# A change to a kernel

A Trainium2 kernel in raw Bass. Each change is traced through the code before it is run; then its result is given, and at the end why.

## The inputs

The reference program's inputs, by name, type and shape:

~~~text
L0_attn_x: float32 [2, 2048, 256]
L0_attn_Wq: float32 [256, 2048]
L0_attn_Wk: float32 [256, 2048]
L0_attn_Wv: float32 [256, 2048]
L0_attn_Wo: float32 [2048, 256]
L0_attn_betas: float32 [1, 16, 1, 128]
L0_ffn_gate_w: float32 [32, 256]
L0_ffn_gate_bias: float32 [32]
L0_ffn_w1: float32 [32, 256, 128]
L0_ffn_w2: float32 [32, 128, 256]
L0_ffn_w3: float32 [32, 256, 128]
L0_ffn_shared_gate: float32 [256, 256]
L0_ffn_shared_up: float32 [256, 256]
L0_ffn_shared_down: float32 [256, 256]
~~~

## The kernel

This version passes the check below. Parts that the changes do not touch are left out, as marked.

~~~python
import math
import concourse.bass as bass
from concourse import mybir
from contextlib import ExitStack
fp32 = mybir.dt.float32
fp32r = mybir.dt.float32r
u32 = mybir.dt.uint32
i32 = mybir.dt.int32
ALU = mybir.AluOpType
ACT = mybir.ActivationFunctionType
AX = mybir.AxisListType
B, S, D = 2, 2048, 256
H, DK = 16, 128
SEG = 64
BLK = 2 * SEG
NBLK = S // BLK
NC = D // 128
HG = 4
NG = H // HG
T = HG * B
ZC = DK + 1
E, F, FS = 32, 128, 256
GR, GE = 4, 8
TOPK = 4
N = B * S
PIECES = H
QR = SEG // PIECES
CAP = 2 * (256 * TOPK // E)
ROW = D + E
# ... lines 30 to 42 left out
def link_on(eng, sem, base, noted=None):
    count = [0]
    def link(ins, alone=False):
# ... lines 46 to 51 left out
def layer(nc, ctx, io, scratch, out):
    def sb(name, shape, dt=fp32):
        return ctx.enter_context(nc.sbuf_tensor(name, shape, dt))
    def sem(name):
        return ctx.enter_context(nc.semaphore(name))
# ... lines 57 to 59 left out
    TG = 2
    NTG = NBLK // TG
    FRONT = 4
    PART = (NBLK - 3) * BLK // 2
    RB = 8
    MB = 4
    FC = FS // 128
    QUARTERS = N // QUART
    YB = 4
    NK = NBLK // YB
    NT = NBLK * NG
# ... lines 71 to 75 left out
    WR, WC = 4, 2
    GO, PLACE = [0, 1, 3, 2], [0, 1, 2, 1]
# ... lines 78 to 84 stand in the diff
            size = math.prod(shape[1:])
# ... lines 86 to 95 left out
        w_hi, w_lo = (first.enter_context(nc.sbuf_tensor(name, [128, NG, 3, NC, HG * DK], fp32r))
                      for name in ("w_hi", "w_lo"))
    shared_place = sb("shared_place", [128, 2 * NG * 3 * NC * HG * DK])
    with ExitStack() as first:
        xt_hi, xt_lo = (first.enter_context(nc.sbuf_tensor(name, [128, NC, 2, BLK], fp32r))
                        for name in ("xt_hi", "xt_lo"))
        step_place = first.enter_context(nc.sbuf_tensor("step_place", [128, STEP_PLACE], fp32))
        att_hi, att_lo = (first.enter_context(
            nc.sbuf_tensor(name, [128, PIECES, 3, B * 2 * MR], fp32r)) for name in ("att_hi", "att_lo"))
        wo = first.enter_context(nc.sbuf_tensor("wo", [128, WR, 2, D], fp32r))
        behind = first.enter_context(nc.sbuf_tensor("behind", [128, CAP + 1 + NP], fp32))
    expert_place = sb("expert_place", [128, 2 * NC * 2 * BLK + STEP_PLACE + 6 * PIECES * B * MR * 2
                                       + 2 * WR * D + CAP + 1 + NP])
# ... lines 109 to 114 stand in the diff
    sil = take([128, FC, TG * B * BLK])
    sh = take([128, FC, TG * B * BLK])
    xt = take([128, 5 * TG, NC, B, BLK])
    acc = take([128, NBLK, B, D])
# ... lines 119 to 127 left out
    first_kept = shared_place[:, NG * 3 * NC * HG * DK + PART:NG * 3 * NC * HG * DK + PART + CAP]
    flat_toks = toks[:, :, :].rearrange("p e c -> p (e c)")
    at = 2 * CAP + 2 * BLK
    mid, mid_kept = flat_toks[0:B * E, 0:at], flat_toks[0:B * E, at:at + CAP]
# ... lines 132 to 140 left out
    w2 = we[:, :, EB * NC * 2 * F:EB * (NC * 2 * F + D)].rearrange("p i (e d) -> p i e d", e=EB)
# ... lines 142 to 148 stand in the diff
    pickv = rows_place[0:B * E, at:at + BLK]
# ... lines 150 to 167 left out
    am = [take([128, 2, HG, DK]), take([128, 1, HG, DK])]
# ... lines 169 to 174 stand in the diff
    x_cols = turned[:, :]
    x1t = turned[:, :].rearrange("p (c b t) -> p c b t", c=NC, b=B)
# ... lines 177 to 179 left out
    at = 2 * NC * 2 * BLK + STEP_PLACE
# ... lines 181 to 184 left out
    wo_fourth = expert_place[:, at:at + WR * D]
# ... lines 186 to 192 stand in the diff
    zero = sb("zero", [128, ZEROS])
# ... lines 194 to 207 left out
    wsum = sb("wsum", [128, 3, B])
    desc = sb("desc", [B * E, BLK])
# ... lines 210 to 213 left out
    yt = expert_place[:, 0:NBLK * B * D].rearrange("p (n b d) -> p n b d", n=NBLK, b=B)
    def bank(name):
        return ctx.enter_context(nc.psum_tensor(name, [128, 512], fp32))
    bank_p = [bank("bank_p0"), bank("bank_p1")]
    bank_a, bank_v = bank("bank_a"), bank("bank_v")
# ... lines 219 to 225 left out
    names = ("w_hi_done w_lo_done bt_arrived bt_exp bt_ready bt_stored "
             "rows_arrived ident_ready "
             "gw_arrived gwt_mm gwt_ready const_ready zero_ready zeroed desc_ready "
             "x_arrived xres_arrived x_normed xt_mm xt_hi_ready xt_lo_ready "
# ... lines 230 to 241 stand in the diff
             "wc_ready y_added out_stored").split()
# ... lines 243 to 251 stand in the diff
    FIRST = [[1, 2, 0]] + [[1, 0, 2]] * (NG - 1)
# ... lines 253 to 260 left out
    GATE_STEPS, PICK_STEP, STATS_STEPS, NEWTONS = 20, 15, 5, 3
    LN_STEPS = STATS_STEPS + 3 * NEWTONS
# ... lines 263 to 279 stand in the diff
        return [t[:, :, PLACE[n % NG], :].rearrange("p a (b s m) -> p b s a m", b=B, s=2)[:, :, seg, :, :]
# ... lines 281 to 283 left out
    def _(sp):
        def load_w(g):
            for m in FIRST[g]:
                if g:
                    sp.wait_ge(w_arrived[m], 16 * g)
                w = io[("Wq", "Wk", "Wv")[m]].rearrange("(c p) n -> p c n", p=128)
                sp.dma_start(w_land[:, g, m, :, :], w[:, :, GO[g] * HG * DK:(GO[g] + 1) * HG * DK]
                             ).then_inc(w_arrived[m], 16)
        def load_betas(n):
            if n:
                sp.wait_ge(s["vb_ready"], 2 * n)
            g = n % NG
# ... lines 296 to 320 stand in the diff
            for q in range(4):
                b, part = divmod(q, 2)
                at = b * S + part * PART
                sp.dma_start(first_picks[q * E:(q + 1) * E, :], scratch["picks"][:, at:at + PART]
                             ).then_inc(s["picks_arrived"], 16)
        def body(blk, first, last):
# ... lines 327 to 329 left out
# ... lines 330 to 342 stand in the diff
# ... lines 343 to 363 left out
# ... lines 364 to 369 stand in the diff
# ... lines 370 to 383 left out
        def load_res(half):
# ... lines 385 to 391 stand in the diff
            for b, g, seg, p in parts():
# ... lines 393 to 409 stand in the diff
            sp.wait_ge(s["pickv_ready"], blk + 1)
            for b in range(B):
                at = b * S + (blk - 1) * BLK
# ... lines 413 to 419 left out
        def load_batch(i):
            e = slice(i * EB, (i + 1) * EB)
            for which, n in enumerate(("w1", "w3")):
                sp.dma_start(w13[:, i, :, :, which, :].rearrange("p e c f -> p (e c) f"),
                             io[n][e].rearrange("e (c p) f -> p (e c) f", p=128)
                             ).then_inc(we_arrived[i], 16)
            sp.dma_start(w2[:, i, :, :], io["w2"][e].rearrange("e p d -> p e d")
                         ).then_inc(we_arrived[i], 16)
# ... lines 428 to 434 stand in the diff
                sp.dma_start(t[:, :, :], io[n].rearrange("(c p) f -> p c f", p=128)
                             ).then_inc(s2["shared_arrived"], 16)
            load_columns(0)
            load_columns(1)
        def more_columns():
            sp.wait_ge(s["v_mm"], 2 * (NT - NG + 3))
            load_columns(2)
# ... lines 442 to 487 stand in the diff
# ... lines 488 to 500 left out
        for half in range(2):
            rows = ROWS[half]
            nc.gpsimd.affine_select(out=mask[rows, :], in_=mask[rows, :], compare_op=ALU.is_ge,
                                    fill=MASKED, base=0, pattern=[[-1, SEG]],
# ... lines 505 to 512 stand in the diff
# ... lines 513 to 525 left out
        nc.gpsimd.iota(junk[:, :], pattern=[[0, NB], [128, 2]], base=N, channel_multiplier=1,
                       allow_small_or_imprecise_dtypes=True).then_inc(s2["id_ready"], 1)
        nc.gpsimd.memset(first_half[:, :], 0.0).then_inc(s2["id_ready"], 1)
        pool.wait_ge(s2["id_ready"], 2)
        nc.gpsimd.memset(first_half[HALF[0], :], 1.0).then_inc(s2["id_ready"], 1)
        nc.gpsimd.iota(spare[:, :], pattern=[[1, CAP]], base=0, channel_multiplier=0,
# ... lines 532 to 547 stand in the diff
                hi, lo, copy = att_parts(n, seg)
                nc.gpsimd.tensor_tensor(lo, copy, hi.bitcast(fp32), ALU.subtract
                                        ).then_inc(s["att_split"], 1)
        def load_wo(k):
# ... lines 552 to 561 stand in the diff
                n = blk * NG + g
                nxt = not (last and g == NG - 1)
                pool.wait_ge(s["s_max"], n + 1)
                nc.gpsimd.tensor_tensor(sm[:, :, :], sm[:, :, :],
                                        smx[:, :].unsqueeze(2).to_broadcast([128, T, SEG]),
                                        ALU.subtract).then_inc(s["s_shifted"], 1)
                if n >= 2:
# ... lines 569 to 581 stand in the diff
                    for seg in range(2):
                        values_kept(n + 1, seg)
                    for seg in range(2):
# ... lines 585 to 599 stand in the diff
# ... lines 600 to 634 left out
    def _(act):
# ... lines 636 to 682 left out
        def read_out(n, seg):
# ... lines 684 to 693 left out
            ins.then_inc(s["am_ready"], 1)
        def attended(n):
            blk, g = divmod(n, NG)
            half = 2 * blk - (2, 1, 1, 0)[g]
# ... lines 698 to 704 stand in the diff
                got = seg_bank[seg][:, :].rearrange("p (b a m) -> p b a m", b=B, a=PIECES)
# ... lines 706 to 717 stand in the diff
# ... lines 718 to 724 left out
        nc.scalar.activation(gwt[:, :, :], bank_s[:, 0:NC * E], ACT.Copy
# ... lines 726 to 731 stand in the diff
        for i in range(1, 3):
# ... lines 733 to 739 stand in the diff
                n = blk * NG + g
                nxt = not (last and g == NG - 1)
# ... lines 742 to 754 left out
# ... lines 755 to 763 stand in the diff
                if g == 3 and not first:
# ... lines 765 to 783 left out
        def logits_exp(blk):
            act.wait_ge(s["lg_mm"], blk)
            nc.scalar.activation(eg[:, :, :], bank_a[:, 0:B * E], ACT.Exp, scale=-1.0
                                 ).then_inc(s["lg_exp"], 1)
        def side_x1t(blk):
            act.wait_ge(s["x1t_mm"], blk)
            act.wait_ge(s["xt_lo_ready"], min(blk + 2, NBLK))
            if blk > NBLK - 2:
                act.wait_ge(s["x1t_stored"], 16 * (blk - 1))
                act.wait_ge(s["lg_mm"], blk - 1)
            nc.scalar.activation(turned[:, :], bank_a[:, :], ACT.Copy).then_inc(s["x1t_ready"], 1)
        def shared_silu(g, fc):
            act.wait_ge(s2["g_mm"], FC * g + fc + 1)
            if g:
                act.wait_ge(s2["sh_ready"], FC * (g - 1) + fc + 1)
            nc.scalar.activation(sil[:, fc, :], bank_g[fc][:, :], ACT.Silu
# ... lines 800 to 815 stand in the diff
# ... lines 816 to 847 left out
# ... lines 848 to 854 stand in the diff
# ... lines 855 to 914 left out
        def delta(n, seg, more=True):
# ... lines 916 to 956 left out
        def out_add(k, bank=bank_v):
# ... lines 958 to 964 left out
            nc.vector.tensor_tensor(rows, rows, bank[:, 0:D], ALU.add).then_inc(s["out_added"], 1)
        def x1_rows(blk):
            return [x_half[(2 * (blk - 1) + f) % 3] for f in range(2)]
        def x1_stats(blk):
            dve.wait_ge(s["out_added"], 2 * QS * blk if blk < NBLK else SLOTS - QS + 1)
            norm_stats(ln_x1, x1_rows(blk), "ln2_step", (blk - 1) * LN_STEPS)
        def x1_newton(blk, first_round, rounds):
# ... lines 972 to 980 stand in the diff
            return link_on(dve, s["gate_step"], (blk - 1) * GATE_STEPS + before, s["dve_noted"])
# ... lines 982 to 1017 left out
        def gate_picks(blk):
# ... lines 1019 to 1023 left out
# ... lines 1024 to 1035 stand in the diff
            dve.wait_ge(s["pickt_mm"], blk)
            dve.wait_ge(s["desc_ready"], B + blk - 1)
            if NBLK - 2 <= blk < NBLK:
                at = 2 * CAP + (blk - NBLK + 2) * BLK
# ... lines 1040 to 1063 left out
        done_rounds = [0]
        def earliest(count):
            for _ in range(count):
                first_earliest(done_rounds[0])
                done_rounds[0] += 1
# ... lines 1069 to 1083 left out
        for seg in range(2):
# ... lines 1085 to 1095 left out
        def shared_mul(g, fc):
            dve.wait_ge(s2["sil_ready"], FC * g + fc + 1)
            dve.wait_ge(s2["u_mm"], FC * g + fc + 1)
            if g:
                dve.wait_ge(s2["d_mm"], TG * g)
            nc.vector.tensor_tensor(sh[:, fc, :], sil[:, fc, :], bank_u[fc][:, :], ALU.mult
                                    ).then_inc(s2["sh_ready"], 1)
# ... lines 1103 to 1105 left out
            nc.vector.tensor_tensor(a, a, bank_d[k][:, :], ALU.add).then_inc(s2["acc_ready"], 1)
        link = link_on(dve, s2["top_step"], 0)
        def top8(out, values, r):
            link(nc.vector.max(out[:, 8 * r:8 * r + 8], values))
            link(nc.vector.match_replace(out=values, in_to_replace=out[:, 8 * r:8 * r + 8],
                                         in_values=values, imm_value=-1.0))
        dve.wait_ge(s["const_ready"], 3)
        dve.wait_ge(s["bt_stored"], 32)
        def body(blk, first, last):
            for g in range(NG):
# ... lines 1116 to 1147 left out
                    x1_newton(blk, 2, 1)
# ... lines 1149 to 1155 stand in the diff
                state(n, g, 0)
# ... lines 1157 to 1189 left out
                    x1_newton(blk, 0, 1)
# ... lines 1191 to 1197 stand in the diff
                    state_last(n, g, 1)
                    state(n, g, 1)
        def gate(blk):
# ... lines 1201 to 1205 left out
            gate_picks(blk)
# ... lines 1207 to 1223 stand in the diff
        rows = x_half[(2 * NBLK - 1) % 3]
        nc.vector.tensor_tensor(rows, rows, bank_v[:, 0:D], ALU.add).then_inc(s["out_added"], 1)
        x1_stats(NBLK)
# ... lines 1227 to 1239 stand in the diff
                                        mid_kept[b * E:(b + 1) * E, :])
# ... lines 1241 to 1251 stand in the diff
                shared_mul(2, 0)
# ... lines 1253 to 1320 left out
        for i in range(NP + 3):
# ... lines 1322 to 1333 left out
            if i < NP:
                if i % 2 == 0:
                    same_tokens(i // 2)
# ... lines 1337 to 1344 stand in the diff
            nc.vector.tensor_tensor(a, a, y, ALU.add).then_inc(s2["y_added"], 1)
# ... lines 1346 to 1363 left out
    def _(pe):
        mm = nc.tensor.matmul
        def x_transposes(bank=bank_a):
# ... lines 1367 to 1461 left out
        def attended_transposes(n):
            for seg in range(2):
                pe.wait_ge(s["att_summed"], 2 * n + seg + 1)
                if seg and n >= 2:
                    pe.wait_ge(s["out_added"], 2 * n - 2)
                out = seg_bank[seg][:, :].rearrange("p (b a j q) -> p b a j q", b=B, j=HG, q=QR)
                t = am[0][:, n % 2] if seg == 0 else am[1][:, 0]
                for j in range(HG):
                    ins = nc.tensor.transpose(out[:, :, :, j, :], t[:, j, :], by_piece[seg][:, :])
                ins.then_inc(s["att_mm"], 1)
        def probability_transposes(n):
            pe.wait_ge(s["p_ready"], n + 1)
            for j in range(HG):
                ins = nc.tensor.transpose(
                    bank_s[:, j * BLK:(j + 1) * BLK],
# ... lines 1477 to 1500 stand in the diff
            for b in range(B):
                for c in range(NC):
                    ins = mm(bank_a[:, b * E:(b + 1) * E], x1t[:, c, b, :], gwt[:, c, :],
                             start=c == 0, stop=c == NC - 1)
            ins.then_inc(s["lg_mm"], 1)
        def pick_transposes(blk):
            pe.wait_ge(s["gate_step"], GATE_STEPS * (blk - 1) + PICK_STEP)
            nc.tensor.transpose(bank_a[0:B * E, 0:BLK], pick[:, :, :].rearrange("p b e -> p (b e)"),
                                ident[:, :]).then_inc(s["pickt_mm"], 1)
# ... lines 1510 to 1527 left out
        for seg in range(2):
# ... lines 1529 to 1537 left out
        def shared_half(g, fc, which):
            w, bank_w, done = ((sg, bank_g, "g_mm"), (su, bank_u, "u_mm"))[which]
            if g:
                pe.wait_ge(s2["sil_ready"] if which == 0 else s2["sh_ready"], FC * (g - 1) + fc + 1)
            x = xt[:, TG * XSLOT[g]:TG * XSLOT[g] + TG]
            for c in range(NC):
                ins = mm(bank_w[fc][:, :], w[:, c, fc * 128:(fc + 1) * 128],
                         x[:, :, c, :, :].rearrange("p n b t -> p n (b t)"),
                         start=c == 0, stop=c == NC - 1)
# ... lines 1547 to 1553 stand in the diff
            pe.wait_ge(s2["sh_ready"], FC * g + FC)
            for k in range(TG):
                if g:
                    pe.wait_ge(s2["acc_ready"], TG * (g - 1) + k + 1)
                for b in range(B):
                    for fc in range(FC):
                        col = (k * B + b) * BLK
                        ins = mm(bank_d[k][:, b * D:(b + 1) * D], sh[:, fc, col:col + BLK],
                                 sd[:, fc, :], start=fc == 0, stop=fc == FC - 1)
                ins.then_inc(s2["d_mm"], 1)
# ... lines 1564 to 1616 left out
        def body(blk, first, last):
            for g in range(NG):
# ... lines 1619 to 1622 left out
                if nxt:
# ... lines 1624 to 1627 left out
                    for h in range(2):
                        pe.wait_ge(s["ksig_ready"], 2 * n + h + 1)
                        project_t(h, gn, 1).then_inc(s["k_mm"], 1)
                        if h == 0 and n >= 3:
                            pe.wait_ge(s["att_summed"], 2 * n)
                            project_out(2 * n - 5)
                else:
# ... lines 1635 to 1642 stand in the diff
# ... lines 1643 to 1689 left out
# ... lines 1690 to 1720 stand in the diff
# ... lines 1721 to 1746 left out
def build(nc, args, out):
    io = dict(zip(("x", "Wq", "Wk", "Wv", "Wo", "betas", "gate_w", "gate_bias", "w1", "w2", "w3",
                   "shared_gate", "shared_up", "shared_down"), args))
    scratch = {
        "x1": nc.dram_tensor("x1_rows", (NBLK, 128, B * D), fp32).ap(),
        "x1t": nc.dram_tensor("x1_normed_t", (NBLK, 128, NC * B * BLK), fp32).ap(),
        "rows": nc.dram_tensor("expert_rows", (N + CAP, ROW), fp32).ap(),
        "picks": nc.dram_tensor("picks", (E, N), fp32).ap(),
        "wo": nc.dram_tensor("wo_parts", (128, H, 2, D), fp32r).ap(),
# ... lines 1756 to 1787 left out
~~~

## The check

Each version is built for the chip and then run in the instruction-level simulator with its race detector on. The run must end, and the outputs must be finite and agree with the reference within bounds. A version can fail by a data race, a semaphore race, a deadlock, NaN or inf, wrong values, a read of memory that it has not written, or a refusal by the build. The simulator fills memory that was never written with NaN and refuses most reads of bytes that still belong to an earlier tile.

## Change 1, to the kernel above

~~~diff
--- before.py
+++ after.py
@@ -78,7 +78,6 @@
     MR = HG * QR
     QS = PIECES // WR
     SLOTS = 2 * NBLK * QS
-    MID_THEN = 3
     def carve(region):
         at = [0]
         def take(shape, dt=fp32):
@@ -109,6 +108,9 @@
     w_land = shared_place[:, NG * 3 * NC * HG * DK:].rearrange(
         "p (g m c n) -> p g m c n", g=NG, m=3, c=NC)
     take = carve(shared_place)
+    ACC_LAST = 2 * NC * FS + FC * D + 2 * FC * TG * B * BLK + 5 * TG * NC * B * BLK + (NBLK - YB) * B * D
+    MERGES = ACC_LAST + YB * B * D + E * CAP
+    ROWS_IN = MERGES + MB * 3 * 128 + 4 * D
     sg = take([128, NC, FS])
     su = take([128, NC, FS])
     sd = take([128, FC, D])
@@ -142,7 +144,8 @@
     take = carve(step_place)
     rows_place = sb("rows_place", [128, 3 * D + B * ROW + BLK + 3 * B * E])
     x_half = [rows_place[:, i * D:(i + 1) * D] for i in range(3)]
-    xrow = rows_place[:, 3 * D:3 * D + B * ROW].rearrange("p (b d) -> p b d", b=B)
+    xrow = rows_place[:, 3 * D:3 * D + 2 * D].rearrange("p (f d) -> p f d", f=2)
+    xw = rows_place[:, 5 * D:5 * D + B * E].rearrange("p (b e) -> p b e", b=B)
     gw, betas = rows_place[0:E, 0:D], rows_place[0:H, D:D + DK]
     bt = rows_place[0:H, D + DK:D + 2 * DK], rows_place[0:H, D + 2 * DK:D + 3 * DK]
     at = 3 * D + B * ROW
@@ -169,6 +172,7 @@
     rd = take([128, 2, 2 * HG])
     mask = take([128, SEG])
     ident = sb("ident", [128, 128])
+    by_half = ident[:, :].rearrange("p (g u i) -> p u g i", g=2, u=2 * B)
     by_piece = [take([128, 128]) for i in range(2)]
     turned = sb("turned", [128, NC * B * BLK])
     x_in = turned[:, :].rearrange("p (b d) -> p b d", b=B)
@@ -186,7 +190,15 @@
     wo_more = att_lo[:, :, :, :].rearrange("p a g m -> p (a g m)")
     wo_raw = [wo_land[:, i * WR * D:(i + 1) * WR * D] for i in range(3)] + [
         wo_fourth]
-    wo_parts = [wo[:, :, :, :], wo_more[:, WR * D:3 * WR * D].rearrange("p (i w d) -> p i w d", i=WR, w=2)]
+    def pieces(t):
+        return t.rearrange("p (i w d) -> p i w d", i=WR, w=2)
+    size = 2 * WR * D
+    wo_parts = [wo[:, :, :, :], pieces(wo_more[:, WR * D:3 * WR * D]),
+                pieces(att_hi[:, :, :, :].rearrange("p a g m -> p (a g m)")[:, 0:size]), wo[:, :, :, :]]
+    last_hi, last_lo = (t[:, :, :, :, :].rearrange("p g m c n -> p (g m c n)") for t in (w_hi, w_lo))
+    at = NG * 3 * NC * HG * DK
+    wo_last = [pieces(last_hi[:, at - size:at])] + [
+        pieces(last_lo[:, i - at:i - at + size]) for i in (ACC_LAST, MERGES, ROWS_IN)]
     ln_x, ln_x1 = [{part: sb(f"{part}_{of}", [128, B] + width) for part, width in
                     (("st", [6]), ("mv", [2]), ("v", []), ("rs", []), ("a", []), ("b", []))}
                    for of in ("x", "x1")]
@@ -230,12 +242,12 @@
              "q_mm k_mm v_mm s_mm kt_mm pt_mm numk_mm numq_mm upd_mm av_mm att_mm "
              "q_raw q_parts q_sig k_raw k_parts k_sig v_ready vb_ready vo_ready ksig_ready "
              "s_masked s_max s_shifted s_exp s_inv p_ready pt_ready "
-             "rdk_ready rdq_ready mem3_ready wo_used wo_moved wo_split att_split out_added x_turned dl_ready am_ready mem_ready att_summed att_ready "
+             "rdk_ready rdq_ready mem3_ready wo_used wo_moved wo_split weights_stored att_split out_added x_turned dl_ready am_ready mem_ready att_summed att_ready "
              "x1_normed x1_stored x1t_mm x1t_ready x1t_stored lg_mm lg_exp "
              "row_stored pickt_mm pickv_ready pickv_stored picks_arrived list_step lists_kept ln1_step ln2_step gate_step "
              "dve_noted").split()
     s = {n: sem(n) for n in names}
-    names2 = ("last_row_stored shared_arrived id_ready "
+    names2 = ("last_moved shared_arrived id_ready "
              "top_step sel_mm idx_ready toks_stored toks_arrived ident_kept merge_ready hits_ready "
              "target_step out_idx_ready g_mm u_mm sil_ready sh_ready d_mm acc_ready "
              "added t_mm rt_ready h_mm silu_ready hh_ready ht_mm ht_ready y_mm ys_ready m_mm yo_ready "
@@ -243,9 +255,10 @@
     s2 = {n: sem("p2_" + n) for n in names2}
     w_arrived = [sem(f"w_arrived{m}") for m in range(3)]
     wo_arrived = sem("wo_arrived")
+    wo_landed = [sem(f"wo_landed{c}") for c in range(2)]
     we_arrived = [sem(f"we_arrived{i}") for i in range(NB)]
     gathered = [sem(f"gathered{p}") for p in range(NP)]
-    xt_arrived = [sem(f"xt_arrived{g}") for g in range(NTG)]
+    xt_arrived = {g: sem(f"xt_arrived{g}") for g in (1, 2, 4, 5, 6, 7)}
     acc_arrived = [sem(f"acc_arrived{k}") for k in range(NK)]
     ROUNDS = CAP // 8
     ROWS = [slice(0, SEG), slice(SEG, BLK)]
@@ -263,17 +276,11 @@
     def blocks(eng, body):
         for blk in range(NBLK):
             body(blk, blk == 0, blk == NBLK - 1)
-    row_parts = scratch["rows"][0:N, :].rearrange("(b n s f g i) d -> b n g s i f d", b=B, s=2, f=2, g=2, i=MR)
+    row_parts = scratch["rows"][0:N, 0:D].rearrange("(b n s f g i) d -> b n g s i f d", b=B, s=2, f=2, g=2, i=MR)
     def parts():
         return [(b, g, seg, slice(((2 * g + b) * 2 + seg) * MR, ((2 * g + b) * 2 + seg + 1) * MR))
                 for b in range(B) for g in range(2) for seg in range(2)]
-    def store_last(eng, queue, b):
-        o = out.rearrange("b (n s f g i) d -> b n g s i f d", s=2, f=2, g=2, i=MR)
-        for k in range(NBLK - TG, NBLK):
-            eng.wait_ge(s2["acc_ready"], k + 1)
-            for b1, g, seg, p in parts():
-                if b1 == b:
-                    queue.dma_start(o[b, k, g, seg], acc[p, k, :, :]).then_inc(s2["out_stored"], 16)
+    weight_parts = scratch["rows"][0:N, D:ROW].rearrange("(b n p) e -> n p b e", b=B, p=BLK)
     def maps(t, n, h):
         return t[:, 0:2 + n % 2:1 + n % 2, HB * h:HB * h + HB, :, :].rearrange("p s j b t -> p s (j b t)")
     def att_parts(n, seg):
@@ -296,25 +303,31 @@
             sp.dma_start(beta_rows[:, :, :].rearrange("p j d -> p (j d)"),
                          scratch["betas"][HG * GO[g]:HG * GO[g] + HG, :].rearrange("h d -> (h d)").unsqueeze(0)
                          .to_broadcast([128, HG * DK])).then_inc(s["rows_arrived"], 16)
+        def land_wo(c):
+            sp.dma_start(wo_raw[c].rearrange("p (h n) -> p h n", h=WR),
+                         io["Wo"].rearrange("(h p) n -> p h n", p=128)[:, WR * c:WR * (c + 1), :]
+                         ).then_inc(wo_landed[c // 2], 16)
         def store_wo(c):
             sp.wait_ge(s["wo_split"], 2 * c + 2)
-            sp.dma_start(scratch["wo"][:, c * WR:(c + 1) * WR, :, :].bitcast(fp32), wo_parts[c % 2].bitcast(fp32)
-                         ).then_inc(s["wo_moved"], 16)
+            sp.dma_start(scratch["wo"][:, c * WR:(c + 1) * WR, :, :].bitcast(fp32), wo_parts[c].bitcast(fp32)
+                         ).then_inc(s["wo_moved"] if c else wo_landed[0], 16)
         x_blocks = io["x"].rearrange("b (n p) d -> n p b d", p=BLK)
         sp.dma_start(x_in, x_blocks[0]).then_inc(s["x_arrived"], 16)
         load_w(0)
         sp.dma_start(gw, io["gate_w"]).then_inc(s["gw_arrived"], 16)
-        for c in range(QS):
-            sp.dma_start(wo_raw[c].rearrange("p (h n) -> p h n", h=WR),
-                         io["Wo"].rearrange("(h p) n -> p h n", p=128)[:, WR * c:WR * (c + 1), :]
-                         ).then_inc(s["wo_moved"], 16)
+        sp.wait_ge(s["gw_arrived"], 16)
+        land_wo(0)
+        land_wo(1)
+        load_w(1)
         sp.wait_ge(s["bt_ready"], 2)
         sp.dma_start(scratch["betas"], bt[1]).then_inc(s["bt_stored"], 16)
-        load_w(1)
+        land_wo(2)
+        land_wo(3)
         sp.wait_ge(s["bt_stored"], 16)
         load_betas(0)
         sp.dma_start(gbias[:, :, :], io["gate_bias"].unsqueeze(0).unsqueeze(0)
                      .to_broadcast([128, B, E])).then_inc(s["bt_stored"], 16)
+        store_wo(0)
         def load_picks():
             sp.wait_ge(s["pickv_stored"], 16 * B * (NBLK - 3))
             sp.wait_ge(s["v_mm"], 2 * (NT - NG + 1))
@@ -330,13 +343,12 @@
             load_betas(n + 1)
             if first:
                 load_x(1)
-                for g in range(2, NG):
-                    load_w(g)
-                store_wo(0)
+                load_w(2)
                 store_wo(1)
-                load_res(0)
+                load_w(3)
                 store_wo(2)
                 store_wo(3)
+                load_res(0)
                 zero_part(0)
                 spare = scratch["rows"][N:N + CAP, :].rearrange("n d -> (n d)").rearrange(
                     "(p k m) -> p k m", p=128, k=4)
@@ -364,6 +376,8 @@
             if not first:
                 store_columns(blk)
             load_res(2 * blk + 1)
+            if not first:
+                store_rows(blk)
         def load_x(blk):
             if blk == 1:
                 sp.wait_ge(s["xt_mm"], 1)
@@ -385,7 +399,7 @@
             blk, f = divmod(half, 2)
             if half >= 3:
                 sp.wait_ge(s["x1_normed"], (half - 3) // 2 + 1)
-                sp.wait_ge(s["x1_stored"], 32 * ((half - 3) // 2 + 1))
+                sp.wait_ge(s["x1_stored"], 256 * ((half - 3) // 2 + 1))
             else:
                 sp.wait_ge(s["gwt_mm"], 1)
             x = io["x"].rearrange("b (n s f g i) d -> b n f g s i d", n=NBLK, s=2, f=2, g=2)
@@ -393,17 +407,24 @@
                 sp.dma_start(x_half[half % 3][p, :], x[b, blk, f, g, seg]).then_inc(s["xres_arrived"], 16)
         def at(ap, blk):
             return ap[blk - 1:blk] if isinstance(blk, int) else ap[bass.ds(blk - 1, 1)]
+        def store_half(half):
+            blk, f = divmod(half, 2)
+            x1 = scratch["x1"].rearrange("n (s f g i) (b d) -> n f b g s i d", s=2, f=2, g=2, b=B)
+            for b, g, seg, p in parts():
+                sp.dma_start(x1[blk, f, b, g, seg], x_half[half % 3][p, :]).then_inc(s["x1_stored"], 16)
         def store_x1(blk):
-            sp.wait_ge(s["out_added"], 2 * QS * blk if blk < NBLK else SLOTS - QS + 1)
+            sp.wait_ge(s["out_added"], 2 * QS * blk)
             for f in range(2):
-                sp.dma_start(scratch["x1"][blk - 1][:, f * D:(f + 1) * D],
-                             x_half[(2 * (blk - 1) + f) % 3]).then_inc(s["x1_stored"], 16)
+                store_half(2 * (blk - 1) + f)
         def store_columns(blk):
             sp.wait_ge(s["x1t_ready"], blk)
             sp.dma_start(at(scratch["x1t"], blk).rearrange("n p d -> p (n d)"),
                          turned[:, :]).then_inc(s["x1t_stored"], 16)
         def store_routing(blk):
             sp.wait_ge(s["gate_step"], GATE_STEPS * blk)
+            sp.dma_start(weight_parts[blk - 1], xw).then_inc(s["weights_stored"], 16)
+        def store_rows(blk):
+            sp.wait_ge(s["x1_normed"], blk)
             for b, g, seg, p in parts():
                 sp.dma_start(row_parts[b, blk - 1, g, seg], xrow[p, :, :]).then_inc(s["row_stored"], 16)
         def store_picks(blk):
@@ -428,7 +449,8 @@
         def load_columns(g):
             r = slice(g * TG, (g + 1) * TG)
             sp.dma_start(xt[:, XSLOT[g] * TG:(XSLOT[g] + 1) * TG].rearrange("p n a b c -> p n (a b c)"),
-                         scratch["x1t"][r].rearrange("n p d -> p n d")).then_inc(xt_arrived[g], 16)
+                         scratch["x1t"][r].rearrange("n p d -> p n d")
+                         ).then_inc(s2["shared_arrived"] if g == 0 else xt_arrived[2 if g == 3 else g], 16)
         def shared_loads():
             sp.wait_ge(s["v_mm"], 2 * (NT - NG + 2))
             for t, n in ((sg, "shared_gate"), (su, "shared_up"), (sd, "shared_down")):
@@ -442,46 +464,53 @@
             load_columns(3)
         blocks(sp, body)
         sp.wait_ge(s["v_mm"], 2 * NT)
+        sp.wait_ge(s["att_ready"], 2 * NT)
+        for i in range(2):
+            load_batch(i)
+        sp.wait_ge(s["out_added"], SLOTS - QS)
+        store_half(2 * NBLK - 2)
+        load_batch(2)
+        store_routing(NBLK - 1)
+        sp.wait_ge(s["out_added"], SLOTS - QS + 1)
+        store_half(2 * NBLK - 1)
+        for i in range(3, 5):
+            load_batch(i)
+        store_columns(NBLK)
+        sp.wait_ge(s["wo_used"], SLOTS)
         sp.wait_ge(s["lists_kept"], 1)
-        sp.wait_ge(s["x1_stored"], 32 * (NBLK - 1))
+        sp.wait_ge(s["x1_stored"], 256 * NBLK)
         for k in range(NK - 1):
             load_blocks(acc, "x1", k, acc_arrived)
-        sp.wait_ge(s["att_ready"], 2 * NT)
-        for i in range(5):
-            load_batch(i)
-        store_x1(NBLK)
+        store_routing(NBLK)
         for i in range(5, NB):
             load_batch(i)
-        store_columns(NBLK)
         sp.wait_ge(s["x1t_stored"], 16 * NBLK)
-        sp.wait_ge(s["x1_stored"], 32 * NBLK)
         load_blocks(acc, "x1", NK - 1, acc_arrived)
         sp.wait_ge(s2["u_mm"], 4 * FC)
         load_columns(4)
         for g in range(5, NTG):
             sp.wait_ge(s2["added"], 64 * (g - 4))
             load_columns(g)
-        y = scratch["y"][0:N, :].rearrange("(b n s f g i) d -> b f g s i n d", b=B, s=2, f=2, g=2, i=MR)
-        o = out.rearrange("b (n s f g i) d -> b f g s i n d", s=2, f=2, g=2, i=MR)
+        y = scratch["y"][0:N, :].rearrange("(b n p) d -> p n b d", b=B, p=BLK)
+        o = out.rearrange("b (n p) d -> p n b d", p=BLK)
         sp.wait_ge(s2["h_mm"], NP)
         sp.wait_ge(s2["added"], 16 * NP)
-        for k in range(1, NK, 2):
-            n = slice((k - 1) * YB, (k + 1) * YB)
-            for b, g, seg, p in parts():
-                for f in range(2):
-                    sp.dma_start(yt[p, n, f, :], y[b, f, g, seg][:, n, :]).then_inc(acc_arrived[k], 16)
+        for k in range(NK):
+            for b in range(B):
+                sp.dma_start(yt[:, k * YB:(k + 1) * YB, b, :], y[:, k * YB:(k + 1) * YB, b, :]
+                             ).then_inc(acc_arrived[k], 16)
         def store(lo, hi):
-            for b, g, seg, p in parts():
-                for f in range(2):
-                    sp.dma_start(o[b, f, g, seg][:, lo:hi, :], acc[p, lo:hi, f, :]
-                                     ).then_inc(s2["out_stored"], 16)
+            for b in range(B):
+                sp.dma_start(o[:, lo:hi, b, :], acc[:, lo:hi, b, :]).then_inc(s2["out_stored"], 16)
         for k in range(NK - 1):
             sp.wait_ge(s2["y_added"], k + 1)
             store(k * YB, (k + 1) * YB)
         sp.wait_ge(s2["y_added"], NK)
         store((NK - 1) * YB, NBLK - TG)
-        store_last(sp, sp, 0)
-        sp.wait_ge(s2["out_stored"], 16 * (16 * NK + 8 * TG))
+        for k in range(NBLK - TG, NBLK):
+            sp.wait_ge(s2["acc_ready"], k + 1)
+            store(k, k + 1)
+        sp.wait_ge(s2["out_stored"], 16 * B * (NK + TG))
     @block.gpsimd
     def _(pool):
         nc.gpsimd.memset(ident[:, :], 0.0).then_inc(s["ident_ready"], 1)
@@ -505,8 +534,7 @@
                                     channel_multiplier=1).then_inc(s["const_ready"], 1)
         pool.wait_ge(s["const_ready"], 3)
         for b in range(B):
-            nc.gpsimd.iota(desc[b * E:(b + 1) * E, :], pattern=[[-MR, 2], [-S, B], [-SEG, 2], [-1, MR]],
-                           base=N - 2 * MR * b,
+            nc.gpsimd.iota(desc[b * E:(b + 1) * E, :], pattern=[[-1, BLK]], base=N - b * S,
                            channel_multiplier=0, allow_small_or_imprecise_dtypes=True
                            ).then_inc(s["desc_ready"], 1)
         def values_kept(n, seg):
@@ -532,16 +560,24 @@
                        allow_small_or_imprecise_dtypes=True).then_inc(s2["id_ready"], 1)
         pool.wait_ge(s2["id_ready"], 4)
         pool.wait_ge(s["zero_ready"], 2)
+        def wo_high(c):
+            pool.wait_ge(wo_landed[c // 2], 32)
+            pool.wait_ge(s["wo_split"], 2 * c)
+            if c == 3:
+                pool.wait_ge(wo_landed[0], 48)
+            nc.gpsimd.tensor_copy(wo_parts[c][:, :, 0, :], wo_raw[c].rearrange("p (i d) -> p i d", i=WR)
+                                  ).then_inc(s["wo_split"], 1)
+        def wo_low(c):
+            pool.wait_ge(s["wo_split"], 2 * c + 1)
+            nc.gpsimd.tensor_tensor(wo_parts[c][:, :, 1, :],
+                                    wo_raw[c].rearrange("p (i d) -> p i d", i=WR),
+                                    wo_parts[c][:, :, 0, :].bitcast(fp32), ALU.subtract
+                                    ).then_inc(s["wo_split"], 1)
+        wo_low(0)
         for seg in range(2):
             values_kept(0, seg)
         for seg in range(2):
             values_attended(0, seg)
-        def wo_low(c):
-            pool.wait_ge(s["wo_split"], 2 * c + 1)
-            nc.gpsimd.tensor_tensor(wo_parts[c % 2][:, :, 1, :],
-                                    wo_raw[c].rearrange("p (i d) -> p i d", i=WR),
-                                    wo_parts[c % 2][:, :, 0, :].bitcast(fp32), ALU.subtract
-                                    ).then_inc(s["wo_split"], 1)
         def attended_low(n):
             for seg in range(2):
                 pool.wait_ge(s["att_ready"], 2 * n + seg + 1)
@@ -552,10 +588,14 @@
             if k:
                 pool.wait_ge(s["wo_used"], k)
             else:
-                pool.wait_ge(s["wo_moved"], 32 * QS)
+                pool.wait_ge(wo_landed[0], 48)
+                pool.wait_ge(s["wo_moved"], 16 * (QS - 1))
             pool.dma_start(wo[:, :, :, :], scratch["wo"][:, k % QS * WR:(k % QS + 1) * WR, :, :]
                            ).then_inc(wo_arrived, 16)
-        wo_low(0)
+        def load_last(c):
+            pool.wait_ge(s["v_mm"], 2 * NT)
+            pool.dma_start(wo_last[c], scratch["wo"][:, c * WR:(c + 1) * WR, :, :]
+                           ).then_inc(s2["last_moved"], 16)
         wo_low(1)
         def body(blk, first, last):
             for g in range(NG):
@@ -569,13 +609,17 @@
                     load_wo(2 * n - 4)
                 if n:
                     attended_low(n - 1)
+                if n == 0:
+                    for c in range(2, QS):
+                        wo_high(c)
+                        wo_low(c)
+                if not nxt:
+                    for c in range(QS):
+                        load_last(c)
                 pool.wait_ge(s["s_inv"], 2 * n + 2)
                 nc.gpsimd.tensor_tensor(sm[:, :, :], sm[:, :, :],
                                         sinv[:, :].unsqueeze(2).to_broadcast([128, T, SEG]),
                                         ALU.mult).then_inc(s["p_ready"], 1)
-                if n == 0:
-                    wo_low(2)
-                    wo_low(3)
                 if n >= 2:
                     load_wo(2 * n - 3)
                 if nxt:
@@ -585,15 +629,13 @@
                         values_attended(n + 1, seg)
         blocks(pool, body)
         attended_low(NT - 1)
-        for k in range(SLOTS - QS, SLOTS):
-            load_wo(k)
-        for n in range(NBLK - 2, NBLK):
-            pool.wait_ge(s["gate_step"], GATE_STEPS * (n + 1))
-            for b, g, seg, p in parts():
-                pool.dma_start(row_parts[b, n, g, seg], xrow[p, :, :]
-                               ).then_inc(s2["last_row_stored"], 16)
-        pool.wait_ge(s["row_stored"], 128 * (NBLK - 2))
-        pool.wait_ge(s2["last_row_stored"], 256)
+        pool.wait_ge(s["x1_normed"], NBLK)
+        for b, g, seg, p in parts():
+            pool.dma_start(row_parts[b, NBLK - 1, g, seg], xrow[p, :, :]
+                           ).then_inc(s2["last_moved"], 16)
+        pool.wait_ge(s["row_stored"], 128 * (NBLK - 1))
+        pool.wait_ge(s["weights_stored"], 16 * NBLK)
+        pool.wait_ge(s2["last_moved"], 16 * QS + 128)
         pool.wait_ge(s["zeroed"], 16 * (NBLK + 1))
         pool.wait_ge(s2["top_step"], 4 * ROUNDS + 4)
         pool.dma_start(scratch["toks"], idxf[:, 2, :]).then_inc(s2["toks_stored"], 16)
@@ -698,7 +740,8 @@
             if half >= 0:
                 act.wait_ge(s["wo_used"], QS * (half + 1))
             if n == 0:
-                act.wait_ge(s["wo_moved"], 32 * QS)
+                act.wait_ge(wo_landed[0], 48)
+                act.wait_ge(s["wo_moved"], 16 * (QS - 1))
             for seg in range(2):
                 act.wait_ge(s["att_mm"], 2 * n + seg + 1)
                 hi, _, copy = att_parts(n, seg)
@@ -706,12 +749,10 @@
                 nc.scalar.activation(hi, got, ACT.Copy)
                 nc.scalar.activation(copy, got, ACT.Copy).then_inc(s["att_ready"], 1)
         def wo_high(c):
-            act.wait_ge(s["wo_moved"], 16 * QS)
+            act.wait_ge(wo_landed[c // 2], 32)
             if c:
                 act.wait_ge(s["wo_split"], 2 * c)
-            if c >= 2:
-                act.wait_ge(s["wo_moved"], 16 * (QS + 2))
-            nc.scalar.activation(wo_parts[c % 2][:, :, 0, :], wo_raw[c].rearrange("p (i d) -> p i d", i=WR),
+            nc.scalar.activation(wo_parts[c][:, :, 0, :], wo_raw[c].rearrange("p (i d) -> p i d", i=WR),
                                  ACT.Copy).then_inc(s["wo_split"], 1)
         split_hi(0, 0)
         xt_hi_part(1)
@@ -726,6 +767,7 @@
                              ).then_inc(s["gwt_ready"], 1)
         for seg in range(2):
             values(0, seg)
+        wo_high(0)
         split_hi(1, 0)
         for h in range(2):
             queries(0, h)
@@ -733,7 +775,6 @@
             split_hi(1, i)
         for h in range(2):
             key_rows(0, h)
-        wo_high(0)
         wo_high(1)
         def body(blk, first, last):
             for g in range(NG):
@@ -755,9 +796,6 @@
                 if nxt:
                     for h in range(2):
                         queries(n + 1, h)
-                if n == 0:
-                    wo_high(2)
-                    wo_high(3)
                 if first and g + 2 < NG:
                     split_hi(g + 2, 1)
                     split_hi(g + 2, 2)
@@ -800,16 +838,17 @@
                                  ).then_inc(s2["sil_ready"], 1)
         blocks(act, body)
         attended(NT - 1)
+        for g, fc in ((0, 1), (1, 0), (1, 1)):
+            shared_silu(g, fc)
+        side_x1t(NBLK)
+        shared_silu(2, 0)
+        logits_exp(NBLK)
+        act.wait_ge(s["wo_used"], SLOTS)
         for part in (0, 2):
             ins = nc.scalar.activation(merge[:, :, part, CAP:128],
                                        ident[:, CAP:128].unsqueeze(1).to_broadcast([128, MB, CAP]),
                                        ACT.Copy)
         ins.then_inc(s2["ident_kept"], 1)
-        for g, fc in ((0, 1), (1, 0), (1, 1)):
-            shared_silu(g, fc)
-        side_x1t(NBLK)
-        shared_silu(2, 0)
-        logits_exp(NBLK)
         for g, fc in ((2, 1), (3, 0), (3, 1)):
             shared_silu(g, fc)
         def columns(p):
@@ -848,7 +887,6 @@
         for g in range(FRONT, NTG):
             for fc in range(FC):
                 shared_silu(g, fc)
-        store_last(act, act, 1)
     @block.vector
     def _(dve):
         def split_lo(g, i):
@@ -972,9 +1010,7 @@
             norm_newton(ln_x1, rounds, "ln2_step",
                         (blk - 1) * LN_STEPS + STATS_STEPS + 3 * first_round)
         def x1_apply(blk):
-            if blk == NBLK:
-                dve.wait_ge(s2["last_row_stored"], 128)
-            elif blk > 1:
+            if blk > 1:
                 dve.wait_ge(s["row_stored"], 128 * (blk - 1))
             norm_apply(ln_x1, xrow, x1_rows(blk), "x1_normed")
         def gate_link(blk, before):
@@ -1024,12 +1060,14 @@
             link(v.tensor_scalar(pick[:, :, :], trp[:, :, 0:E], BIG, None, ALU.is_equal))
         def gate_weights(blk):
             link, v = gate_link(blk, PICK_STEP), nc.vector
+            if blk > 1:
+                dve.wait_ge(s["weights_stored"], 16 * (blk - 1))
             link(v.tensor_tensor(wsel[:, :, :], score[:, :, :], pick[:, :, :], ALU.mult))
             link(v.tensor_reduce(wsum[:, 0, :], wsel[:, :, :], axis=AX.X, op=ALU.add))
             link(v.tensor_scalar_add(wsum[:, 1, :], wsum[:, 0, :], 1e-20))
             link(v.reciprocal(wsum[:, 2, :], wsum[:, 1, :]))
             for b in range(B):
-                ins = v.tensor_scalar(xrow[:, b, D:ROW], wsel[:, b, :], wsum[:, 2, b:b + 1], 2.0,
+                ins = v.tensor_scalar(xw[:, b, :], wsel[:, b, :], wsum[:, 2, b:b + 1], 2.0,
                                       ALU.mult, ALU.mult)
             link(ins)
         def picks(blk):
@@ -1149,7 +1187,7 @@
                 if first and g == 0:
                     split_lo(1, 2)
                 if last:
-                    earliest((1, 1, 0, 0)[g])
+                    earliest((1, 1, 0, 2)[g])
                 state_last(n, g, 0)
                 if nxt:
                     sigma_k(n + 1, 1)
@@ -1191,7 +1229,7 @@
                 if g == 2 and blk > 1:
                     picks(blk - 1)
                 if last:
-                    earliest((0, 2, 1, 1)[g])
+                    earliest((0, 2, 1, 3)[g])
                 if g == 2 and not last:
                     xt_lo_part(blk + 2)
                 if nxt:
@@ -1207,17 +1245,9 @@
             gate_weights(blk)
         blocks(dve, body)
         attended(NT - 1)
+        shared_mul(0, 0)
         out_add(SLOTS - QS - 1, bank_o)
         gate(NBLK - 1)
-        shared_mul(0, 0)
-        earliest(ROUNDS + 1)
-        dve.wait_ge(s["list_step"], 2 * ROUNDS)
-        for q in range(4):
-            b, part = divmod(q, 2)
-            ins = nc.vector.tensor_copy(mid[b * E:(b + 1) * E, part * CAP:(part + 1) * CAP],
-                                        first_kept[q * E:(q + 1) * E, :])
-        ins.then_inc(s["lists_kept"], 1)
-        picks(NBLK - 1)
         shared_mul(0, 1)
         dve.wait_ge(s["wo_used"], SLOTS)
         dve.wait_ge(s["xres_arrived"], 128 * 2 * NBLK)
@@ -1227,13 +1257,19 @@
         x1_newton(NBLK, 0, NEWTONS)
         x1_apply(NBLK)
         shared_mul(1, 0)
+        earliest(2 * ROUNDS - done_rounds[0])
+        dve.wait_ge(s["list_step"], 2 * ROUNDS)
+        for q in range(4):
+            b, part = divmod(q, 2)
+            ins = nc.vector.tensor_copy(mid[b * E:(b + 1) * E, part * CAP:(part + 1) * CAP],
+                                        first_kept[q * E:(q + 1) * E, :])
+        ins.then_inc(s["lists_kept"], 1)
+        picks(NBLK - 1)
         dve.wait_ge(s["pickv_ready"], NBLK)
         dve.wait_ge(s["lists_kept"], 1)
-        for r in range(MID_THEN):
-            top8(mid_kept, mid, r)
         gate(NBLK)
         shared_mul(1, 1)
-        for r in range(MID_THEN, ROUNDS):
+        for r in range(ROUNDS):
             top8(mid_kept, mid, r)
         for b in range(B):
             ins = nc.vector.tensor_copy(last_picks[:, b * CAP:(b + 1) * CAP],
@@ -1241,11 +1277,11 @@
         link(ins)
         picks(NBLK)
         dve.wait_ge(s["pickv_ready"], NBLK + 1)
-        for k in range(NK - 1):
-            dve.wait_ge(acc_arrived[k], 16)
         for r in range(ROUNDS):
             top8(sel, last_picks, r)
             if r == 0:
+                for k in range(NK - 1):
+                    dve.wait_ge(acc_arrived[k], 16)
                 for k in range(TG):
                     shared_add(0, k)
             if r == 4:
@@ -1337,8 +1373,7 @@
                 else:
                     targets(i // 2)
         def sum_add(k):
-            dve.wait_ge(acc_arrived[k], 16)
-            dve.wait_ge(acc_arrived[k // 2 * 2 + 1], 16 + 16 * 16)
+            dve.wait_ge(acc_arrived[k], 16 + 16 * B)
             dve.wait_ge(s2["acc_ready"], min((k + 1) * YB, NBLK - TG))
             a = acc[:, k * YB:(k + 1) * YB, :, :].rearrange("p n b d -> p (n b d)")
             y = yt[:, k * YB:(k + 1) * YB, :, :].rearrange("p n b d -> p (n b d)")
@@ -1477,24 +1512,27 @@
                     sm[:, j * B:j * B + B, :].rearrange("p b t -> p (b t)"), ident[:, :])
             ins.then_inc(s["pt_mm"], 1)
         def project_out(k, bank=bank_v, start=True, stop=True):
+            place, arrived, count = ((wo, wo_arrived, 16 * (k + 1)) if k < SLOTS - QS else
+                                     (wo_last[k % QS], s2["last_moved"], 16 * QS))
             half, quarter = divmod(k, QS)
             g = slice(half % 2, half % 2 + 2)
             if quarter == 0:
                 pe.wait_ge(s["att_split"], 4 * (half + 1))
-            pe.wait_ge(wo_arrived, 16 * (k + 1))
+            pe.wait_ge(arrived, count)
             for i in range(WR):
                 a = quarter * WR + i
                 for which, (x, w) in enumerate(((att_hi, 0), (att_hi, 1), (att_lo, 0))):
-                    ins = mm(bank[:, 0:D], x[:, a, g, :].rearrange("p g m -> p (g m)"), wo[:, i, w, :],
+                    ins = mm(bank[:, 0:D], x[:, a, g, :].rearrange("p g m -> p (g m)"), place[:, i, w, :],
                              start=start and i == 0 and which == 0,
                              stop=stop and i == WR - 1 and which == 2)
             ins.then_inc(s["wo_used"], 1)
         def x1_transposes(blk):
             pe.wait_ge(s["x1_normed"], blk)
+            to = bank_a[:, :].rearrange("p (c u f x) -> p c f u x", c=NC, u=2 * B, f=2)
             for c in range(NC):
-                for b in range(B):
-                    ins = nc.tensor.transpose(bank_a[:, (c * B + b) * BLK:(c * B + b + 1) * BLK],
-                                              xrow[:, b, c * 128:(c + 1) * 128], ident[:, :])
+                for f in range(2):
+                    ins = nc.tensor.transpose(to[:, c, f, :, :], xrow[:, f, c * 128:(c + 1) * 128],
+                                              by_half)
             ins.then_inc(s["x1t_mm"], 1)
         def logits(blk):
             pe.wait_ge(s["x1t_ready"], blk)
@@ -1547,7 +1585,7 @@
             ins.then_inc(s2[done], 1)
         def shared_up(g, fc):
             if fc == 0:
-                pe.wait_ge(xt_arrived[g], 16)
+                pe.wait_ge(xt_arrived[2 if g == 3 else g], 32 if g == 3 else 16)
             for which in range(2):
                 shared_half(g, fc, which)
         def shared_down(g):
@@ -1635,8 +1673,7 @@
                     pe.wait_ge(s["att_summed"], 2 * n)
                     project_out(2 * n - 5)
                     pe.wait_ge(s["ksig_ready"], 2 * n + 2)
-                    pe.wait_ge(s2["shared_arrived"], 48)
-                    pe.wait_ge(xt_arrived[0], 16)
+                    pe.wait_ge(s2["shared_arrived"], 64)
                     shared_half(0, 0, 0)
                 if n:
                     attended_transposes(n - 1)
@@ -1690,31 +1727,29 @@
                 if nxt:
                     scores(n + 1, False)
         blocks(pe, body)
+        shared_half(0, 1, 0)
+        attended_transposes(NT - 1)
         k = SLOTS - QS
         project_out(k - 1, bank_o)
-        attended_transposes(NT - 1)
-        shared_half(0, 1, 0)
         shared_half(0, 1, 1)
-        pe.wait_ge(s["att_ready"], 2 * NT)
-        project_out(k, bank_v, True, False)
         pe.wait_ge(xt_arrived[1], 16)
         shared_half(1, 0, 0)
-        project_out(k + 1, bank_v, False, False)
+        pe.wait_ge(s["att_ready"], 2 * NT)
+        for i in range(QS):
+            project_out(k + i, bank_v, i == 0, i == QS - 1)
+        shared_half(1, 0, 1)
         pick_transposes(NBLK - 1)
-        shared_half(1, 0, 1)
-        project_out(k + 2, bank_v, False, False)
         shared_half(1, 1, 0)
-        project_out(k + 3, bank_v, False, True)
-        shared_half(1, 1, 1)
         pe.wait_ge(s["out_added"], k + 1)
-        shared_down(0)
         pe.wait_ge(s["pickv_ready"], NBLK)
         x1_transposes(NBLK)
-        pe.wait_ge(xt_arrived[2], 16)
+        pe.wait_ge(xt_arrived[2], 32)
+        shared_half(1, 1, 1)
         shared_half(2, 0, 0)
         logits(NBLK)
         shared_half(2, 0, 1)
         shared_half(2, 1, 0)
+        shared_down(0)
         pe.wait_ge(s["lg_exp"], NBLK)
         pick_transposes(NBLK)
         shared_half(2, 1, 1)
~~~

### Trace

1. Diff in order.
- Constants ACC_LAST, MERGES and ROWS_IN place `wo_last` in the old w_hi/w_lo area.
- `xrow` becomes [128, f, D], with a separate `xw` and `by_half`.
- `wo_parts` gets four places.
- Semaphores `weights_stored`, `last_moved` and `wo_landed` appear, and `xt_arrived` becomes a dict.
- `row_parts` and `weight_parts` split the row store.
- SP: Wo loads are reordered, and `store_half`, `store_rows` and a new tail are added.
- Pool: `desc` iota, `wo_high(2)`, `wo_high(3)`, `load_last` and the last row store.
- ACT: `wo_high` moves; the `ident_kept` copies now follow `wo_used`.
- DVE: `x1_apply` waits, `gate_weights` into `xw`, `earliest` counts, and a reordered tail.
- PE: `project_out` source, `x1_transposes`, `xt_arrived` waits, and a reordered tail in which `shared_down(0)` moves late.

2. Wo staging. `land_wo(0)` and `land_wo(1)` bring `wo_landed[0]` to 32. `store_wo(0)` adds 16 only after `wo_split` >= 2, hence after ACT's wait for 32. Pool's c == 3 needs 48 before rewriting `wo`, whose part 0 has then been stored. `wo_landed[1]` reaches 32. `wo_moved` gets three stores, 48 = 16*(QS-1). `attended(0)` waits both before it writes att_hi, where part 2 stood. Part 2 is written after `wo_split` >= 4. The exact place of `wo_land` is in left-out lines. Nothing printed contradicts these counts.

3. Does `load_last` overwrite something live? sg, su and sd take 1536 words, sil and sh 2048, xt 5120, so acc starts at 8704. ACC_LAST = 8704 + 6144 = 14848, MERGES = 18944, ROWS_IN = 21504, each used for 2048 words. The first place is 10240..12288. `first_picks` and `first_kept` occupy 12288..13184, `mid` starts at 16896; neither is touched. Pool waits `v_mm` 2*NT. SP's acc loads and ACT's merge writes wait `wo_used` SLOTS. This closes on the printed lines.

4. `last_moved`: four loads give 64, eight row stores give 192 = 16*QS+128. Can a row store meet PE's wait for 64? They need `x1_normed` 16, which follows `wo_used` SLOTS, which follows PE's wait. No.

5. Token order. x_half partition is g*64+b*32+s*16+i. `by_half` reads partition g*64+u*16+i with u = 2b+s, and `to[:, c, f]` writes column c*256+u*64+f*32+g*16+i, the natural token. `desc` = N - b*S - t agrees, and `weight_parts` matches [p, b, e]. `x1_stored` is 16 DMAs a block, 256. Half 5 waits 512, after half 2 in its slot is stored. `xw` ends at 5D+64 = 3D+B*ROW, inside the old xrow space.

6. Can `x1_apply(blk)` overwrite `xrow` before PE transposes the previous block, now that `store_rows` itself waits only for `x1_normed`? In the passing code `row_stored` 128*(blk-1) needed the gate of blk-1, so that gate had to precede this wait on DVE. It reads logits that follow the transposes. The order holds. Row stores count 15 by SP plus the last by pool; weight stores count 14 in the bodies plus 2 in the tail, if the unseen body call is the one that pool's old n = 14, 15 implies.

7. Column arrivals: shared tensors plus columns 0 make 64; groups 2 and 3 share one semaphore and both waits ask 32. That is consistent.

8. DVE tail. After the loop: `attended(NT - 1)`, `shared_mul(0, 0)`, `out_add`, `gate(NBLK - 1)`, `shared_mul(0, 1)`, the final addition, `x1_stats(NBLK)`, `x1_newton(NBLK, 0, NEWTONS)`, `x1_apply(NBLK)`, `shared_mul(1, 0)`, `earliest(...)`, `lists_kept`, `picks(NBLK - 1)`. With g = 1, `shared_mul` executes `dve.wait_ge(s2["d_mm"], TG * g)`, that is d_mm >= 2. The only printed increment of `d_mm` is in `shared_down`, one per k, so d_mm reaches 2 by `shared_down(0)`.

9. Where is `shared_down(0)` on PE now? The tail is: `shared_half(1, 0, 1)`, `pick_transposes(NBLK - 1)`, `shared_half(1, 1, 0)`, wait `out_added` >= 125, wait `pickv_ready` >= 16, `x1_transposes(NBLK)`, `xt_arrived[2]` >= 32, `shared_half(1, 1, 1)`, `shared_half(2, 0, 0)`, `logits`, `shared_half(2, 0, 1)`, `shared_half(2, 1, 0)`, and only then `shared_down(0)`.

10. Can `pickv_ready` reach 16 earlier? DVE itself waits NBLK after `picks(NBLK - 1)` and NBLK+1 after `picks(NBLK)`; SP's `store_picks` asks blk+1. So 16 belongs to `picks(15)`, which now follows `shared_mul(1, 0)`. DVE waits for `d_mm` 2, PE waits for `pickv_ready` 16 in front of the work that raises `d_mm`. A cycle.

11. Would an error in that count open the cycle? `shared_half(2, 0, 1)` waits `sh_ready` >= FC*1+0+1 = 3. Increment 3 comes from `shared_mul(1, 0)`, which needs d_mm 2, and `shared_down(0)` stands behind `shared_half(2, 0, 1)` on PE. The second cycle needs no value of `pickv_ready`. The Trainium skill's page on PSUM says matmuls start and complete in program order, and the waits sit in PE's stream, so nothing lets `shared_down(0)` run ahead. The old order issued `shared_down(0)` before both waits.

12. Weighing: the new `wo_last` loads, token layout and split stores close. The tail cycle between DVE and PE is met on every schedule. The forecast is a hang in the tail, before block 15's picks are finished; no output is reached.

Verdict before the run: it deadlocks (chance of passing: 3 in 100).

### Result

The version deadlocked.

~~~text
DeadlockException: Deadlock detected!
simulate(): machine quiescent with 42 timeline(s) still parked — deadlock:
  core 0 I-1114: parked on SemWait { wait: SyncWait { sync_type: semaphore, id: 163, ant_name: Some("att_ready"), wait_mode: sem_ge_imm, wait_value: Some(128), wait_reg: None }, receive_overhead_ns: 0 }
  core 0 I-13027: parked on SemWait { wait: SyncWait { sync_type: semaphore, id: 152, ant_name: Some("wo_used"), wait_mode: sem_ge_imm, wait_value: Some(124), wait_reg: None }, receive_overhead_ns: 11 }
  core 0 I-27771: parked on SemWait { wait: SyncWait { sync_type: semaphore, id: 157, ant_name: Some("out_added"), wait_mode: sem_ge_imm, wait_value: Some(124), wait_reg: None }, receive_overhead_ns: 29 }
~~~

## Trying a fix

The cut message prints three of 42 timelines and names no engine. `out_added` 124 fits PE: `attended_transposes(NT - 1)` asks `2 * n - 2` = 124 for segment 1. Update 124 comes from DVE's `out_add(SLOTS - QS - 1, bank_o)`, which needs `project_out(123)`; the change put that behind the transposes. ACT's `attended(63)` asks `wo_used` 4 * 31 = 124, and SP's `att_ready` 128 likely waits behind it. Steps 8 to 11 found a second cycle, behind this one: `shared_mul(1, 0)` needs `d_mm` 2, while `shared_down(0)` stands behind `pickv_ready` 16 and `sh_ready` 3. A repair must issue `project_out(123)` first, and `shared_down(0)` before the `pickv_ready` wait. `shared_half(0, 1, 0)` goes back behind the transposes, because their wait also covers the read of `bank_o`, and the bank map is left out.

~~~diff
--- before.py
+++ after.py
@@ -1728,8 +1728,8 @@
                     scores(n + 1, False)
         blocks(pe, body)
-        shared_half(0, 1, 0)
-        attended_transposes(NT - 1)
         k = SLOTS - QS
         project_out(k - 1, bank_o)
+        attended_transposes(NT - 1)
+        shared_half(0, 1, 0)
         shared_half(0, 1, 1)
         pe.wait_ge(xt_arrived[1], 16)
@@ -1742,4 +1742,5 @@
         shared_half(1, 1, 0)
         pe.wait_ge(s["out_added"], k + 1)
+        shared_down(0)
         pe.wait_ge(s["pickv_ready"], NBLK)
         x1_transposes(NBLK)
@@ -1750,5 +1751,4 @@
         shared_half(2, 0, 1)
         shared_half(2, 1, 0)
-        shared_down(0)
         pe.wait_ge(s["lg_exp"], NBLK)
         pick_transposes(NBLK)
~~~

`project_out(123)` now precedes the wait for its sum. `shared_down(0)` needs `sh_ready` 2 and `out_added` 125, both raised before DVE's `shared_mul(1, 0)`, so `picks(NBLK - 1)` can follow and release `pickv_ready` 16. No count changes, and both moves return to the passing order around bank reuse. The risk is in what the deadlock hid: the new tail's overlays, the token layout and left-out waits. The printed tail closes when walked, so a pass is likelier than not. Chance of passing: 77 in 100.

The patched version passed the check.

The pass confirms that with both moves the tail ends with correct values; it was not run on a chip. No run tested the `shared_down(0)` move or the `shared_half(0, 1, 0)` move alone. The patch cures the fault but gives up starting the last transposes and that half before `project_out(123)`. Putting `shared_half(0, 1, 0)` last rests on a guess about the left-out bank map, so it may be more order than needed. The try's "must" holds only if DVE's order and the waits inside the calls stay as they are, and its "first" means ahead of the segment 1 wait in `attended_transposes(NT - 1)`.

## Why change 1 failed

The deciding rule comes from the code: a wait placed on an engine's stream before work on that same stream, without which its count cannot be reached, never ends. The wait sits inside `attended_transposes`, so moving the call moved the wait with it. The passing kernel was protected by the order of two PE calls: `project_out(k - 1, bank_o)` came first. A chip executing these semaphores would hang too (not run).

The trace in hindsight. The outcome was right, but by a wrong cause. Steps 8 to 11 found a cycle through `d_mm` and `pickv_ready` that lies further on. Step 9 began its list at `shared_half(1, 0, 1)` and so never tested `attended_transposes(NT - 1)` against its `out_added` wait.

Step 12 is false in "The tail cycle between DVE and PE is met on every schedule": PE parks earlier, at 124.

The later cycle is nevertheless real by the printed `sh_ready` 3 and `d_mm` 2 waits, though no run showed it alone. The patched version lacks it: `shared_down(0)` precedes the `pickv_ready` wait, while `picks(NBLK - 1)` still follows `shared_mul(1, 0)`.

Step 1 is loose in "`wo_parts` gets four places": the list has four entries but three places, because entry 3 is `wo` again, which step 2 allows for.

Step 3 guessed at the places of `first_picks` and `mid`, and step 10 inferred which call raises `pickv_ready`. The pass of the patched version fits both but shows neither directly.

To carry over. When a call is moved ahead of another on one engine's stream, expand the waits inside it at the tail's index, and check that no awaited increment depends on the call it has overtaken. After one cycle is found, still walk that stream from the first moved line.
